# A change to a kernel

A Trainium2 kernel in raw Bass for eight cores. Each change is traced through the code before it is run; then its result is given, and at the end why.

## The inputs

From the reference program:

~~~python
kernel_name = 'mk_prb_d1_jaxref_1024_a4d800'
def setup_inputs(seed: int = 0):
    np.random.seed(seed)
    _w = jnp.asarray
    def _L0_attn_setup():
        import jax, jax.numpy as jnp
        import numpy as np
        B, S, H = (2, 8192, 1024)
        NUM_HEADS = 16
        HEAD_DIM = H // NUM_HEADS
        KERNEL = 7
        DILATION = 1
        SCALE = 1.0 / np.sqrt(HEAD_DIM)
        key = jax.random.key(seed)
        ks = jax.random.split(key, 9)
        init = 0.02
        return {'hidden_states': jax.random.normal(ks[0], (B, S, H), dtype=jnp.float32), 'w_q': jax.random.normal(ks[1], (H, H), dtype=jnp.float32) * init, 'b_q': jnp.zeros((H,), dtype=jnp.float32), 'w_k': jax.random.normal(ks[2], (H, H), dtype=jnp.float32) * init, 'b_k': jnp.zeros((H,), dtype=jnp.float32), 'w_v': jax.random.normal(ks[3], (H, H), dtype=jnp.float32) * init, 'b_v': jnp.zeros((H,), dtype=jnp.float32), 'w_o': jax.random.normal(ks[4], (H, H), dtype=jnp.float32) * init, 'b_o': jnp.zeros((H,), dtype=jnp.float32)}
    _L0_attn_in = _L0_attn_setup()
    def _L0_ffn_setup():
        import jax, jax.numpy as jnp
        import numpy as np
        EPS = 1e-05
        @jax.custom_vjp
        def ste_quantize(w):
            scale = jnp.maximum(jnp.mean(jnp.abs(w)), EPS)
            return jnp.clip(jnp.round(w / scale), -1.0, 1.0)
        def _ste_fwd(w):
            return (ste_quantize(w), None)
        def _ste_bwd(_, g):
            return (g,)
        ste_quantize.defvjp(_ste_fwd, _ste_bwd)
        key = jax.random.key(seed)
        k1, k2 = jax.random.split(key)
        x = jax.random.normal(k1, (8, 8192, 1024), dtype=jnp.float32)
        weight = jax.random.normal(k2, (1024, 1024), dtype=jnp.float32) * 0.02
        return {'x': x, 'weight': weight}
    _L0_ffn_in = _L0_ffn_setup()
    _d = {
        "L0_attn_hidden_states": _L0_attn_in["hidden_states"],
        "L0_attn_w_q": _L0_attn_in["w_q"],
        "L0_attn_b_q": _L0_attn_in["b_q"],
        "L0_attn_w_k": _L0_attn_in["w_k"],
        "L0_attn_b_k": _L0_attn_in["b_k"],
        "L0_attn_w_v": _L0_attn_in["w_v"],
        "L0_attn_b_v": _L0_attn_in["b_v"],
        "L0_attn_w_o": _L0_attn_in["w_o"],
        "L0_attn_b_o": _L0_attn_in["b_o"],
        "L0_ffn_weight": _L0_ffn_in["weight"],
    }
    _x0 = _d["L0_attn_hidden_states"]
    _d["L0_attn_hidden_states"] = jax.random.normal(jax.random.fold_in(jax.random.key(seed), 1), (2, 16384, 1024), dtype=_x0.dtype)
    del _x0
    return _d
~~~

## The kernel

This version passes the check below.

~~~python
import contextlib
import ml_dtypes
import numpy as np
import concourse.bass as bass
import concourse.mybir as mybir
from concourse.bass_utils import run_bass_kernel_spmd
F32 = mybir.dt.float32
BF16 = mybir.dt.bfloat16
AF = mybir.ActivationFunctionType
ALU = mybir.AluOpType
AX = mybir.AxisListType
H = 1024
NH = 16
NC = 8
OWN = 4096
TQ = 122
KW = 128
NW = 34
BW = 4
NB = (NW + BW - 1) // BW
BQ = BW * TQ
BK = BQ + KW - TQ
NL = 33
NO = OWN // KW
RT = 5
RC = RT * KW
AR = 2 * KW
ROWS = NL * KW
NEG = -1.0e30
def nwin(b):
    return min(BW, NW - BW * b)
def own_rows(i):
    return min(TQ, OWN - TQ * i)
def queries(b):
    return min(BQ, OWN - BQ * b)
def first_tile(b):
    return BQ * b // KW
def last_tile(b):
    return (TQ * (BW * b + nwin(b)) + KW - TQ - 1) // KW
def out_block(t):
    return min(b for b in range(NB) if first_tile(b) <= t and t + 1 <= last_tile(b))
def out_step(t):
    return (KW * t + KW - 1) // TQ
class Queues:
    def __init__(self):
        self.items = {e: [] for e in ("sync", "gpsimd", "tensor", "vector", "scalar")}
        self.count = {}
        self.point = {}
        self.seen = {e: {} for e in self.items}
    def do(self, eng, f, key=None):
        sem = None
        if key is not None:
            sem = eng
            self.count[sem] = self.count.get(sem, 0) + 1
            self.point[key] = (sem, self.count[sem])
        self.items[eng].append((f, sem, 1))
    def dma(self, eng, slot, f, key):
        self.count[slot] = self.count.get(slot, 0) + 16
        self.point[key] = (slot, self.count[slot])
        self.items[eng].append((f, slot, 16))
    def need(self, eng, *keys):
        for key in keys:
            sem, value = self.point[key]
            if self.seen[eng].get(sem, 0) < value:
                self.seen[eng][sem] = value
                self.items[eng].append((None, sem, value))
def build_program():
    nc = bass.Bass("TRN2", target_bir_lowering=False)
    x_h = nc.dram_tensor("x", [ROWS, H], F32, kind="ExternalInput").ap()
    w_h = {n: nc.dram_tensor(n, [H, H], F32, kind="ExternalInput").ap()
           for n in ("wq", "wk", "wv", "wo", "wft")}
    bias_h = nc.dram_tensor("bias", [128, 24], F32, kind="ExternalInput").ap()
    bo_h = nc.dram_tensor("bo", [128, H], F32, kind="ExternalInput").ap()
    id_h = nc.dram_tensor("idm", [128, 128], BF16, kind="ExternalInput").ap()
    mk_h = nc.dram_tensor("mk", [128, 3 * KW], F32, kind="ExternalInput").ap()
    out_h = nc.dram_tensor("out", [OWN, H], F32, kind="ExternalOutput").ap()
    q = Queues()
    NX, NR, NP = 3, 4, 3
    tile_of = {out_step(t): t for t in range(NO)}
    slots = (["cm", "cb", "ci", "bo"] + [f"{n}{k}{j}" for n in ("wq", "wk", "wv", "wo") for k in range(2) for j in range(2)] + [f"x{k}" for k in range(5)] + [f"r{k}" for k in range(NR)]
             + [f"o{k}" for k in range(NR)] + [f"t{k}{j}" for k in range(3) for j in range(RT)] + [f"te{k}" for k in range(2)]
             + [f"f{k}" for k in range(8)])
    with contextlib.ExitStack() as st:
        def sb(name, cols, dt):
            return st.enter_context(nc.sbuf_tensor(name, [128, cols], dt))
        def ps(name, cols=1024, dt=F32):
            return st.enter_context(nc.psum_tensor(name, [128, cols], dt))
        w_b = {n: sb(n + "_b", 8 * H, BF16) for n in ("wq", "wk", "wv", "wo", "wft")}
        xnt = [sb(f"xnt{k}", 8 * RC, BF16) for k in range(3)]
        qt = [sb(f"qt{k}", 8 * BQ + 8, BF16) for k in range(2)]
        kt = [sb(f"kt{k}", 8 * BK, BF16) for k in range(2)]
        v_sb = [sb(f"v{k}", H, BF16) for k in range(2)]
        x_sb = [sb(f"x{k}", H, F32) for k in range(NX)]
        xn = [sb(f"xn{k}", H, BF16) for k in range(2)]
        sm = [sb(f"sm{k}", 8 * KW, F32) for k in range(2)]
        en = [sb(f"en{k}", 8 * KW, BF16) for k in range(2)]
        et2 = sb("et", 2 * H, BF16)
        et = [et2[:, H * k:H * k + H] for k in range(2)]
        idm = sb("idm_sb", 128, BF16)
        att = sb("att", 8 * AR, BF16)
        xr = [sb(f"xr{k}", H, F32) for k in range(NR)]
        brow = sb("brow", H, F32)
        mk = sb("mk_sb", 3 * KW, F32)
        bias = sb("bias_sb", 24, F32)
        bq8 = sb("bq8", 8, F32)
        bvb = sb("bvb", 8 * 128, BF16)
        ones = sb("ones", 128, F32)
        cst = sb("cst", 4, F32)
        bst = [sb(f"bst{k}", 12, F32) for k in range(2)]
        mv = [sb(f"mv{k}", 4, F32) for k in range(2)]
        nmx = [sb(f"nmx{k}", 8, F32) for k in range(2)]
        den = [sb(f"den{k}", 8, F32) for k in range(2)]
        rec = [sb(f"rec{k}", 8, F32) for k in range(2)]
        wab = sb("wab", 16, F32)
        p_p, p_s, p_f = ps("p_p", 512 * NP), ps("p_s"), ps("p_f")
        p_a = ps("p_a", 512)
        p_t = [p_a[:, :].bitcast(BF16), p_f[:, 0:512].bitcast(BF16)]
        wf32 = ([xr[k][:, :] for k in range(NR)]
                + [xnt[2][:, 2 * H * k:2 * H * k + 2 * H].bitcast(F32) for k in range(2)]
                + [et2[:, :].bitcast(F32), att[:, :].bitcast(F32)])
        sems = {n: st.enter_context(nc.semaphore("s_" + n))
                for n in ["sync", "gpsimd", "tensor", "vector", "scalar"] + slots}
        block = st.enter_context(nc.Block())
        def rows_of(b, c, row, n):
            lo = c * RC + row - KW * first_tile(b)
            return xnt[b % 3][:, lo:lo + n]
        def weight_load(n, half, parts=(0, 1)):
            cols = slice(512 * half, 512 * half + 512)
            for k in parts:
                q.dma("gpsimd", f"{n}{half}{k}", lambda e, k=k: e.dma_start(
                    w_b[n][:, 4 * k * H:(4 * k + 4) * H].rearrange("p (c n) -> p c n", c=4, n=H)[:, :, cols],
                    w_h[n][512 * k:512 * k + 512, cols].rearrange("(c p) n -> p c n", c=4, p=128)),
                    ("w", n, half, k))
        def weight(n, half):
            return [("w", n, half, k) for k in range(2)]
        def constant_load():
            q.dma("sync", "cb", lambda e: e.dma_start(bias[:, :], bias_h[:, :]), "bias")
            q.dma("sync", "cm", lambda e: e.dma_start(mk[:, :], mk_h[:, :]), "mk")
        def consts():
            q.do("vector", lambda e: e.memset(ones[:, :], 1.0))
            q.do("vector", lambda e: e.memset(cst[:, 0:1], 1e-5))
            for k in range(2):
                q.do("vector", lambda e, k=k: e.memset(en[k][:, :], 0.0), "en0")
            for k in range(2):
                q.do("vector", lambda e, k=k: e.memset(qt[k][:, 8 * BQ:8 * BQ + 8], 0.0), "qt0")
            q.do("vector", lambda e: e.memset(cst[:, 1:2], -0.5), "cst")
        def bias_forms():
            q.need("vector", "bias")
            q.do("vector", lambda e: e.tensor_scalar_mul(bq8[:, :], bias[:, 0:8], 0.125), "bq8")
            q.do("vector", lambda e: e.tensor_copy(
                bvb[:, :].rearrange("p (c n) -> p c n", c=8, n=128),
                bias[:, 16:24][:, :, None].broadcast_to([128, 8, 128])), "bvb")
        def x_at(r):
            return {3: sm[0], 4: sm[1]}.get(r, x_sb[r % NX])
        def x_load(r):
            if r >= 5:
                q.need("sync", ("xn", {6: 0, 7: 1}.get(r, r - NX)))
            q.dma("sync", f"x{r % 5}", lambda e: e.dma_start(
                x_at(r)[:, :], x_h[KW * r:KW * r + KW, :]), ("x", r))
        def stats(r):
            xs, bs, m = x_at(r), bst[r % 2], mv[r % 2]
            q.need("vector", ("x", r), "cst")
            for k in range(2):
                q.do("vector", lambda e, k=k: e.bn_stats(
                    bs[:, 6 * k:6 * k + 6], xs[:, 512 * k:512 * k + 512]), ("bst", r, k))
            q.need("vector", ("bst", r, 1))
            if r >= 2:
                q.need("vector", ("xn", r - 2))
            q.do("vector", lambda e: e.bn_aggr(m[:, 0:2], bs[:, 0:12]), ("mv", r))
        def rstd(r):
            m = mv[r % 2]
            q.need("scalar", ("mv", r))
            q.do("scalar", lambda e: e.activation(
                m[:, 2:3], m[:, 1:2], AF.Ln, bias=cst[:, 0:1]), ("ln", r))
            q.need("scalar", ("ln", r))
            q.do("scalar", lambda e: e.activation(
                m[:, 3:4], m[:, 2:3], AF.Exp, scale=cst[:, 1:2]), ("rstd", r))
        def normalise(r):
            xs, m, xo = x_at(r), mv[r % 2], xn[r % 2]
            q.need("vector", ("rstd", r))
            if r >= 2:
                q.need("vector", *xn_read[r - 2])
            q.do("vector", lambda e: e.tensor_scalar(
                xo[:, :], xs[:, :], m[:, 0:1], m[:, 3:4], ALU.subtract, ALU.mult), ("xn", r))
        xn_read = {r: [] for r in range(NL)}
        def region_free(eng, b):
            if b == 2:
                q.need(eng, ("ternk", 4), ("ternk", 5))
            if b >= 3:
                t = max(t for t in range(NO) if out_block(t) == b - 3)
                q.need(eng, ("f", t), ("v", BW * (b - 3) + BW - 1), ("qk", b - 3))
        def region_at(b, r):
            lo = KW * (r - first_tile(b))
            return xnt[b % 3][:, :].rearrange("p (c n) -> p c n", c=8, n=RC)[:, :, lo:lo + KW]
        def xn_by_dma(b, r):
            q.need("sync", ("xn", r))
            region_free("sync", b)
            q.dma("sync", f"t{b % 3}{r - first_tile(b)}", lambda e: e.dma_start_transpose(region_at(b, r), xn[r % 2][:, :]),
                  ("xnt", b, r))
            xn_read[r].append(("xnt", b, r))
        t_last = {}
        def xn_by_pe(r, *blocks):
            q.need("tensor", ("xn", r), "idm")
            if r >= 2:
                q.need("tensor", t_last[r - 2])
            for c in range(8):
                q.do("tensor", lambda e, c=c: e.transpose(
                    p_t[r % 2][:, KW * c:KW * c + KW], xn[r % 2][:, 128 * c:128 * c + 128], idm[:, :]),
                    ("txn", r) if c == 7 else None)
            xn_read[r].append(("txn", r))
            for b in blocks:
                q.need("scalar", ("txn", r))
                q.do("scalar", lambda e, b=b: e.copy(
                    region_at(b, r), p_t[r % 2].rearrange("p (c n) -> p c n", c=8, n=KW)), ("xnt", b, r))
                t_last[r] = ("xnt", b, r)
        jobs = [0]
        def next_bank():
            n = jobs[0]
            jobs[0] += 1
            if n >= NP:
                q.need("tensor", ("pev", n - NP))
            return n, p_p[:, 512 * (n % NP):512 * (n % NP) + 512]
        def tiles_of(b):
            return range(first_tile(b), last_tile(b) + 1)
        def q_job(b, c):
            n, bank = next_bank()
            m = queries(b)
            q.need("tensor", *weight("wq", c // 4), *[("xnt", b, r) for r in tiles_of(b)])
            for k in range(8):
                q.do("tensor", lambda e, k=k: e.matmul(
                    bank[:, 0:m],
                    w_b["wq"][:, k * H + 128 * c:k * H + 128 * c + 128],
                    rows_of(b, k, BQ * b + 3, m),
                    start=(k == 0), stop=(k == 7)), ("pj", n) if k == 7 else None)
            q.need("scalar", ("pj", n), "bq8")
            if b >= 2:
                q.need("scalar", ("s", BW * (b - 2) + BW - 1, 1))
            q.do("scalar", lambda e: e.activation(
                qt[b % 2][:, c * BQ:c * BQ + m], bank[:, 0:m], AF.Identity,
                bias=bq8[:, c:c + 1], scale=0.125), ("pev", n))
            q.point[("q", b, c)] = q.point[("pev", n)]
        def k_job(b, c, by="vector"):
            n, bank = next_bank()
            m = queries(b) + KW - TQ
            q.need("tensor", *weight("wk", c // 4), *[("xnt", b, r) for r in tiles_of(b)])
            for k in range(8):
                q.do("tensor", lambda e, k=k: e.matmul(
                    bank[:, 0:m],
                    w_b["wk"][:, k * H + 128 * c:k * H + 128 * c + 128],
                    rows_of(b, k, BQ * b, m),
                    start=(k == 0), stop=(k == 7)), ("pj", n) if k == 7 else None)
            q.point[("qk", b)] = q.point[("pj", n)]
            q.need(by, ("pj", n), "bias")
            if b >= 2:
                q.need(by, ("s", BW * (b - 2) + BW - 1, 1))
            to = kt[b % 2][:, c * BK:c * BK + m]
            if by == "vector":
                q.do("vector", lambda e: e.tensor_scalar(
                    to, bank[:, 0:m], bias[:, 8 + c:9 + c], None, ALU.add), ("pev", n))
            else:
                q.do("scalar", lambda e: e.activation(
                    to, bank[:, 0:m], AF.Identity, bias=bias[:, 8 + c:9 + c]), ("pev", n))
            q.point[("k", b, c)] = q.point[("pev", n)]
        v_open = {}
        def v_job(i, jh):
            b, w = divmod(i, BW)
            n, bank = next_bank()
            q.need("tensor", *weight("wv", jh), *[("xnt", b, r) for r in tiles_of(b)])
            for k in range(8):
                q.do("tensor", lambda e, k=k: e.matmul(
                    bank, rows_of(b, k, TQ * i, KW),
                    w_b["wv"][:, k * H + 512 * jh:k * H + 512 * jh + 512],
                    start=(k == 0), stop=(k == 7)), ("pj", n) if k == 7 else None)
            if jh == 1:
                q.point[("v", i)] = q.point[("pj", n)]
            v_open[(i, jh)] = (n, bank)
        def v_evict(i, jh):
            n, bank = v_open.pop((i, jh))
            q.need("scalar", ("pj", n))
            if i >= 2:
                q.need("scalar", ("av", i - 2, 1))
            q.do("scalar", lambda e: e.copy(v_sb[i % 2][:, 512 * jh:512 * jh + 512], bank), ("pev", n))
            q.point[("vsb", i, jh)] = q.point[("pev", n)]
        def scores(i, hf):
            b, w = divmod(i, BW)
            q.need("tensor", "qt0")
            for c in range(4 * hf, 4 * hf + 4):
                q.need("tensor", ("q", b, min(c + 1, 7)), ("k", b, c))
            if i >= 1 or hf:
                q.need("tensor", ("sadd", i, 0) if hf else ("sadd", i - 1, 1))
            for c in range(4 * hf, 4 * hf + 4):
                for par in range(2):
                    col = 512 * par + KW * (c % 4)
                    rows = slice(64 * par, 64 * par + 64)
                    q.do("tensor", lambda e, c=c, col=col, rows=rows: e.matmul(
                        p_s[:, col:col + KW],
                        qt[b % 2][rows, c * BQ + w * TQ:c * BQ + w * TQ + KW],
                        kt[b % 2][rows, c * BK + w * TQ:c * BK + w * TQ + KW],
                        start=True, stop=True),
                        ("s", i, hf) if (c % 4 == 3 and par == 1) else None)
        def heads(t, n=TQ):
            return t[0:n, :].rearrange("p (h n) -> p h n", h=8, n=KW)
        def mask_max(i, hf):
            mt = 0 if i == 0 else (2 if i == NW - 1 else 1)
            q.need("vector", ("s", i, hf), "mk")
            if i >= 1:
                q.need("vector", ("en", i - 1, hf))
            q.do("vector", lambda e: e.tensor_tensor(
                heads(sm[hf]), heads(p_s),
                mk[0:TQ, KW * mt:KW * mt + KW][:, None, :].broadcast_to([TQ, 8, KW]),
                ALU.add), ("sadd", i, hf))
            q.need("vector", ("sadd", i, hf))
            if i >= 1:
                q.need("vector", ("exp", i - 1, hf))
            q.do("vector", lambda e: e.tensor_reduce(
                nmx[hf][0:TQ, :], heads(sm[hf]), AX.X, ALU.max, negate=True), ("nmx", i, hf))
        def exps(i, hf, of=range(8)):
            q.need("scalar", ("nmx", i, hf))
            if i >= 1:
                q.need("scalar", ("rec", i - 1, hf))
            for h in of:
                q.do("scalar", lambda e, h=h: e.activation(
                    sm[hf][0:TQ, KW * h:KW * h + KW], sm[hf][0:TQ, KW * h:KW * h + KW], AF.Exp,
                    bias=nmx[hf][0:TQ, h:h + 1], accum_out=den[hf][0:TQ, h:h + 1]),
                    ("exp", i, hf) if h == 7 else None)
        def weights(i, hf):
            q.need("vector", ("exp", i, hf))
            q.do("vector", lambda e: e.reciprocal(rec[hf][0:TQ, :], den[hf][0:TQ, :]), ("rec", i, hf))
            q.need("vector", ("rec", i, hf))
            if i >= 1:
                q.need("vector", ("et", i - 1, hf))
            else:
                q.need("vector", "en0")
            q.do("vector", lambda e: e.tensor_tensor(
                heads(en[hf]), heads(sm[hf]),
                rec[hf][0:TQ, :][:, :, None].broadcast_to([TQ, 8, KW]), ALU.mult), ("en", i, hf))
        def e_transpose(i, hf):
            q.need("sync", ("en", i, hf), ("av", i - 1, hf) if i >= 1 else ("ternk", 6))
            q.dma("sync", f"te{hf}", lambda e: e.dma_start_transpose(
                et[hf].rearrange("p (h n) -> p h n", h=8, n=KW), en[hf][:, :]), ("et", i, hf))
        def att_v(i, hf):
            q.need("tensor", ("et", i, hf), ("vsb", i, hf))
            if i >= 1 or hf:
                q.need("tensor", ("att", i, 0) if hf else ("att", i - 1, 1))
            for c in range(4):
                for par in range(2):
                    col, h = TQ * c, 4 * par + c
                    q.do("tensor", lambda e, c=4 * hf + c, par=par, col=col, h=h: e.matmul(
                        p_a[64 * par:64 * par + 64, col:col + TQ],
                        v_sb[i % 2][:, 128 * c + 64 * par:128 * c + 64 * par + 64],
                        et[hf][:, KW * h:KW * h + TQ],
                        start=True, stop=True), ("av", i, hf) if (c == 3 and par == 1) else None)
        def att_evict(i, hf):
            n = own_rows(i)
            q.need("scalar", ("av", i, hf))
            if i == 0:
                q.need("scalar", ("ternk", 7))
            if TQ * i + n > AR:
                q.need("scalar", ("o", (TQ * i + n - 1 - AR) // KW))
            done = 0
            while done < n:
                at = (TQ * i + done) % AR
                m = min(n - done, AR - at)
                q.do("scalar", lambda e, done=done, at=at, m=m: e.activation(
                    att[:, :].rearrange("p (c n) -> p c n", c=8, n=AR)[:, 4 * hf:4 * hf + 4, at:at + m],
                    p_a[:, 0:4 * TQ].rearrange("p (c n) -> p c n", c=4, n=TQ)[:, :, done:done + m],
                    AF.Copy, scale=wab[:, 13:14]), ("att", i, hf))
                done += m
        def p_out(t):
            return p_s if t == NO - 1 else p_f
        def f_proj(t):
            b = out_block(t)
            acc = p_out(t)
            q.need("tensor", "wft", *[("xnt", b, r) for r in (t, t + 1)])
            if t == NO - 1:
                q.need("tensor", ("sadd", NW - 1, 1))
            elif t >= 1:
                q.need("tensor", ("out", t - 1))
            for k in range(8):
                for jh in range(2):
                    q.do("tensor", lambda e, k=k, jh=jh: e.matmul(
                        acc[:, 512 * jh:512 * jh + 512], rows_of(b, k, KW * t + 3, KW),
                        w_b["wft"][:, k * H + 512 * jh:k * H + 512 * jh + 512],
                        start=(k == 0), stop=False), ("f", t) if (k == 7 and jh == 1) else None)
        def o_proj(t):
            i = out_step(t)
            acc = p_out(t)
            q.need("tensor", *weight("wo", 0), *weight("wo", 1), ("att", i, 0))
            order = [(k, jh) for k in range(8) for jh in range(2)]
            if t == NO - 1:
                order = [(k, jh) for kh in range(2) for jh in range(2) for k in range(4 * kh, 4 * kh + 4)]
            for k, jh in order:
                if (k, jh) == (4, 0):
                    q.need("tensor", ("att", i, 1))
                lo = k * AR + KW * t % AR
                q.do("tensor", lambda e, k=k, jh=jh, lo=lo: e.matmul(
                    acc[:, 512 * jh:512 * jh + 512], att[:, lo:lo + KW],
                    w_b["wo"][:, k * H + 512 * jh:k * H + 512 * jh + 512],
                    start=False, stop=(k == 7)), ("oh", t, jh) if k == 7 else None)
            q.point[("o", t)] = q.point[("oh", t, 1)]
        def xr_load(t):
            q.need("sync", ("st", t - NR) if t >= NR else ("ternk", t))
            q.dma("sync", f"r{t % NR}", lambda e: e.dma_start(
                xr[t % NR][:, :], x_h[3 + KW * t:3 + KW * t + KW, :]), ("xr", t))
        def xr_bias(t):
            q.need("gpsimd", ("xr", t), "brow")
            q.do("gpsimd", lambda e: e.tensor_tensor(
                xr[t % NR][:, :], xr[t % NR][:, :], brow[:, :], ALU.add), ("xrb", t))
        def out_add(t):
            q.need("vector", ("o", t), ("xrb", t))
            q.do("vector", lambda e: e.scalar_tensor_tensor(
                xr[t % NR][:, :], p_f[:, :], wab[:, 12:13], xr[t % NR][:, :], ALU.mult, ALU.add),
                ("out", t))
        def store(t):
            q.need("sync", ("out", t))
            q.dma("sync", f"o{t % NR}", lambda e: e.dma_start(
                out_h[KW * t:KW * t + KW, :], xr[t % NR][:, :]), ("st", t))
        def wf_load(k):
            q.dma("sync", f"f{k}", lambda e: e.dma_start(
                wf32[k], w_h["wft"][128 * k:128 * k + 128, :]), ("wf", k))
        def wf_abs(k, by):
            q.need(by, ("wf", k))
            if by == "vector":
                q.do("vector", lambda e: e.tensor_reduce(
                    wab[:, k:k + 1], wf32[k], AX.X, ALU.add, apply_absolute_value=True), ("wabs", k))
            else:
                q.do("scalar", lambda e: e.activation(
                    w_b["wft"][:, k * H:(k + 1) * H], wf32[k], AF.Abs, accum_out=wab[:, k:k + 1]),
                    ("wabs", k))
        def wf_sum():
            q.need("vector", *[("wabs", k) for k in range(8)])
            q.do("vector", lambda e: e.tensor_reduce(
                wab[:, 8:9], wab[:, 0:8], AX.X, ALU.add), "wsum")
        def wf_scale():
            q.need("tensor", "wsum", t_last[7])
            q.do("tensor", lambda e: e.matmul(
                p_f[:, 0:1], ones[:, :], wab[:, 8:9], start=True, stop=True), "wtot")
            q.need("vector", "wtot")
            q.do("vector", lambda e: e.tensor_scalar(
                wab[:, 9:10], p_f[:, 0:1], 1.0 / (H * H), 1e-5, ALU.mult, ALU.max), "wscale")
            q.need("vector", "wscale")
            q.do("vector", lambda e: e.tensor_scalar_mul(wab[:, 12:13], wab[:, 9:10], -1.0), "wneg")
            q.need("vector", "wneg")
            q.do("vector", lambda e: e.reciprocal(wab[:, 13:14], wab[:, 12:13]))
            q.do("vector", lambda e: e.tensor_scalar_mul(wab[:, 10:11], wab[:, 9:10], 0.5))
            q.do("vector", lambda e: e.tensor_scalar_mul(wab[:, 11:12], wab[:, 9:10], -0.5), "wthr")
        def wf_tern(j, k):
            up = w_b["wft"][:, k * H:(k + 1) * H]
            dn = brow[:, 512 * (j % 2):512 * (j % 2) + 512].bitcast(BF16)
            q.need("vector", "wthr")
            if j >= 2:
                q.need("vector", ("tern", j - 2))
            q.do("vector", lambda e: e.tensor_scalar(
                dn, wf32[k], wab[:, 10:11], None, ALU.is_gt), ("wup", k))
            q.need("vector", ("wup", k))
            q.do("vector", lambda e: e.scalar_tensor_tensor(
                up, wf32[k], wab[:, 11:12], dn, ALU.is_lt, ALU.subtract), ("tern", j))
            q.point["wft"] = q.point[("ternk", k)] = q.point[("tern", j)]
        def bias_half(jh):
            n, bank = next_bank()
            q.need("tensor", *weight("wo", jh), "bvb")
            for k in range(8):
                q.do("tensor", lambda e, k=k: e.matmul(
                    bank, bvb[:, 128 * k:128 * k + 128],
                    w_b["wo"][:, k * H + 512 * jh:k * H + 512 * jh + 512],
                    start=(k == 0), stop=(k == 7)), ("pj", n) if k == 7 else None)
            q.need("vector", ("pj", n), "bo")
            q.do("vector", lambda e: e.tensor_tensor(
                brow[:, 512 * jh:512 * jh + 512], bank, brow[:, 512 * jh:512 * jh + 512],
                ALU.add), ("pev", n))
            q.point["brow"] = q.point[("pev", n)]
        def bias_row():
            bias_half(0)
            bias_half(1)
        x_load(0)
        q.dma("sync", "ci", lambda e: e.dma_start(idm[:, :], id_h[:, :]), "idm")
        for r in (1, 2, 3):
            x_load(r)
        constant_load()
        q.need("gpsimd", ("x", 0))
        weight_load("wq", 0)
        weight_load("wq", 1)
        q.need("sync", ("w", "wq", 0, 1))
        x_load(4)
        consts()
        stats(0)
        rstd(0)
        for r in range(1, 4):
            stats(r)
            normalise(r - 1)
            rstd(r)
            xn_by_pe(r - 1, 0)
        bias_forms()
        normalise(3)
        xn_by_pe(3, 0, 1)
        for r in (5, 6, 7):
            x_load(r)
        q.need("gpsimd", ("x", 5))
        weight_load("wk", 0)
        q.need("sync", ("w", "wk", 0, 0))
        for k in range(8):
            wf_load(k)
        q.need("gpsimd", ("wf", 4))
        weight_load("wk", 1)
        weight_load("wv", 0)
        weight_load("wv", 1)
        weight_load("wo", 0)
        weight_load("wo", 1)
        for c in range(8):
            q_job(0, c)
            if 3 <= c <= 6:
                stats(c + 1)
                rstd(c + 1)
                if c >= 4:
                    normalise(c)
            if 5 <= c <= 6:
                xn_by_pe(c - 1, 1)
        normalise(7)
        for r in range(8, 8 + NX):
            x_load(r)
        xn_by_pe(6, 1)
        xn_by_pe(7, 1)
        for c in range(8):
            q_job(1, c)
        for k in range(8):
            wf_abs(k, "vector")
        wf_sum()
        for c in range(4):
            k_job(0, c, "scalar")
        wf_scale()
        terns = list(enumerate((6, 7, 4, 5, 0, 1, 2, 3)))
        def some_terns(lo, hi):
            for j, k in terns[lo:hi]:
                wf_tern(j, k)
        some_terns(0, 1)
        k_job(1, 0, "scalar")
        scores(0, 0)
        mask_max(0, 0)
        some_terns(1, 2)
        stats(8)
        some_terns(2, 4)
        k_job(1, 1, "scalar")
        for c in range(4, 8):
            exps(0, 0, range(2 * c - 8, 2 * c - 6))
            k_job(0, c, "scalar")
        rstd(8)
        weights(0, 0)
        k_job(1, 2, "scalar")
        scores(0, 1)
        mask_max(0, 1)
        some_terns(4, 6)
        for c in range(3, 6):
            k_job(1, c, "scalar")
            exps(0, 1, ((0, 1), (2, 3, 4), (5, 6, 7))[c - 3])
        weights(0, 1)
        v_job(0, 0)
        v_evict(0, 0)
        v_job(0, 1)
        v_evict(0, 1)
        k_job(1, 6, "scalar")
        e_transpose(0, 0)
        e_transpose(0, 1)
        def stats_of_step(s):
            b = 2 + s // BW
            r = first_tile(b) + 1 + s % BW if b < NB else NL
            return r if b < NB and r <= last_tile(b) else None
        def layer_norm_step(s):
            b, r = 2 + s // BW, stats_of_step(s)
            if r is not None:
                normalise(r)
                if s % BW == 0:
                    xn_by_dma(b, r - 1)
                xn_by_dma(b, r)
                if r + NX < NL:
                    x_load(r + NX)
        def output_step(s):
            before = tile_of.get(s - 1)
            if before is not None:
                out_add(before)
                store(before)
        for s in range(NW):
            b, w = divmod(s, BW)
            n = s + 1
            t = tile_of.get(s)
            after = stats_of_step(s + 1)
            qk = b >= 1 and b + 1 < NB
            if qk or n == NW:
                output_step(s)
                layer_norm_step(s)
            if qk:
                for c in (2 * w, 2 * w + 1):
                    q_job(b + 1, c)
                    k_job(b + 1, c)
            if n < NW:
                scores(n, 0)
                mask_max(n, 0)
                if s == 0:
                    some_terns(6, 7)
                if s == 1:
                    layer_norm_step(0)
                    stats(stats_of_step(1))
                    rstd(stats_of_step(1))
                v_job(n, 0)
                v_evict(n, 0)
                if qk:
                    exps(n, 0)
                v_job(n, 1)
                v_evict(n, 1)
                if s == 0:
                    k_job(1, 7, "scalar")
                if not qk:
                    output_step(s)
                scores(n, 1)
                mask_max(n, 1)
                if not qk and s >= 1:
                    layer_norm_step(s)
            if t is not None and t + 2 < NO and t >= 1:
                xr_load(t + 2)
            if t is not None and t >= 1:
                xr_bias(t)
            if after is not None and s >= 1:
                stats(after)
            if qk and n < NW:
                weights(n, 0)
            att_v(s, 0)
            att_evict(s, 0)
            if not qk and n < NW:
                exps(n, 0)
                weights(n, 0)
            if s == 0:
                some_terns(7, 8)
            if n < NW:
                e_transpose(n, 0)
            if t is not None:
                f_proj(t)
            if n < NW:
                exps(n, 1, range(4))
            att_v(s, 1)
            att_evict(s, 1)
            if n < NW:
                exps(n, 1, range(4, 8))
            if after is not None and s >= 1:
                rstd(after)
            if n < NW:
                weights(n, 1)
                e_transpose(n, 1)
            if s == 0:
                q.need("sync", "wft")
                q.dma("sync", "bo", lambda e: e.dma_start(brow[:, :], bo_h[:, :]), "bo")
                for k in range(3):
                    xr_load(k)
            if t == 0:
                bias_row()
                xr_bias(0)
            if t is not None:
                o_proj(t)
        t = NO - 1
        for jh in range(2):
            cols = slice(512 * jh, 512 * jh + 512)
            q.need("vector", ("oh", t, jh), ("xrb", t))
            q.do("vector", lambda e, cols=cols: e.scalar_tensor_tensor(
                xr[t % NR][:, cols], p_out(t)[:, cols], wab[:, 12:13], xr[t % NR][:, cols],
                ALU.mult, ALU.add), ("outh", jh))
            q.need("sync", ("outh", jh))
            q.dma("sync", f"o{t % NR}", lambda e, cols=cols: e.dma_start(
                out_h[KW * t:KW * t + KW, cols], xr[t % NR][:, cols]), ("st", t))
        for t in range(NO - NR, NO):
            q.need("sync", ("st", t))
        def run(e, items):
            for f, sem, n in items:
                if f is None:
                    e.wait_ge(sems[sem], n)
                elif sem is None:
                    f(e)
                else:
                    f(e).then_inc(sems[sem], n)
        @block.sync
        def _(e):
            run(e, q.items["sync"])
        @block.gpsimd
        def _(e):
            run(e, q.items["gpsimd"])
        @block.tensor
        def _(e):
            run(e, q.items["tensor"])
        @block.vector
        def _(e):
            run(e, q.items["vector"])
        @block.scalar
        def _(e):
            run(e, q.items["scalar"])
    return nc
def make_masks(core):
    t = np.arange(128)[:, None]
    j = np.arange(KW)[None, :]
    band = (j >= t) & (j <= t + 6)
    m = np.stack([band, band, band])
    half = NC // 2
    if core % half == 0:
        m[0][:, :3] = False
    if core % half == half - 1:
        m[2][:, OWN + 3 - TQ * (NW - 1):] = False
    add = np.where(m, np.float32(0.0), np.float32(NEG)).astype(np.float32)
    return np.ascontiguousarray(add.transpose(1, 0, 2).reshape(128, 3 * KW))
def kernel(L0_attn_hidden_states, L0_attn_w_q, L0_attn_b_q, L0_attn_w_k, L0_attn_b_k,
           L0_attn_w_v, L0_attn_b_v, L0_attn_w_o, L0_attn_b_o, L0_ffn_weight):
    x = np.ascontiguousarray(np.asarray(L0_attn_hidden_states, dtype=np.float32).reshape(-1, H))
    n_tok = x.shape[0]
    assert n_tok == NC * OWN
    xp = np.concatenate([np.zeros((3, H), np.float32), x,
                         np.zeros((ROWS - OWN - 3, H), np.float32)], axis=0)
    def vec(b):
        return np.asarray(b, np.float32).reshape(8, 128).T
    shared = {
        "wq": np.ascontiguousarray(L0_attn_w_q, dtype=np.float32),
        "wk": np.ascontiguousarray(L0_attn_w_k, dtype=np.float32),
        "wv": np.ascontiguousarray(L0_attn_w_v, dtype=np.float32),
        "wo": np.ascontiguousarray(L0_attn_w_o, dtype=np.float32),
        "wft": np.ascontiguousarray(np.asarray(L0_ffn_weight, np.float32).T),
        "bias": np.ascontiguousarray(np.concatenate(
            [vec(L0_attn_b_q), vec(L0_attn_b_k), vec(L0_attn_b_v)], axis=1)),
        "bo": np.ascontiguousarray(np.broadcast_to(
            np.asarray(L0_attn_b_o, np.float32).reshape(1, H), (128, H))),
    }
    nc = build_program()
    in_maps = []
    for c in range(NC):
        in_maps.append({**shared, "idm": np.eye(128).astype(ml_dtypes.bfloat16), "x": np.ascontiguousarray(xp[c * OWN:c * OWN + ROWS]),
                        "mk": make_masks(c)})
    res = run_bass_kernel_spmd(nc, in_maps, core_ids=list(range(NC)))
    out = np.concatenate([r["out"] for r in res.results], axis=0)
    return out.reshape(2, n_tok // 2, H).astype(np.float32)
~~~

## The check

Each version is built for the chip and then run in the instruction-level simulator with its race detector on. The run must end, and the outputs must be finite and agree with the reference within bounds. A version can fail by a data race, a semaphore race, a deadlock, NaN or inf, wrong values, a read of memory that it has not written, or a refusal by the build. The simulator fills memory that was never written with NaN and refuses most reads of bytes that still belong to an earlier tile.

## Change 1, to the kernel above

~~~diff
--- before.py
+++ after.py
@@ -27,6 +27,7 @@
 AR = 2 * KW
 ROWS = NL * KW
 NEG = -1.0e30
+LAST = ((0, 512), (512, 256), (768, 256))
 def nwin(b):
     return min(BW, NW - BW * b)
 def own_rows(i):
@@ -366,38 +367,37 @@
                     p_a[:, 0:4 * TQ].rearrange("p (c n) -> p c n", c=4, n=TQ)[:, :, done:done + m],
                     AF.Copy, scale=wab[:, 13:14]), ("att", i, hf))
                 done += m
-        def p_out(t):
-            return p_s if t == NO - 1 else p_f
-        def f_proj(t):
+        def pieces(t):
+            if t < NO - 1:
+                return [(512 * k, 512, p_f[:, 512 * k:512 * k + 512]) for k in range(2)]
+            return [(col, n, p_p[:, 512 * k:512 * k + n]) for k, (col, n) in enumerate(LAST)]
+        def f_proj(t, ks=range(8)):
             b = out_block(t)
-            acc = p_out(t)
             q.need("tensor", "wft", *[("xnt", b, r) for r in (t, t + 1)])
             if t == NO - 1:
-                q.need("tensor", ("sadd", NW - 1, 1))
+                q.need("tensor", *[("pev", jobs[0] - k) for k in range(1, NP + 1)])
             elif t >= 1:
                 q.need("tensor", ("out", t - 1))
-            for k in range(8):
-                for jh in range(2):
-                    q.do("tensor", lambda e, k=k, jh=jh: e.matmul(
-                        acc[:, 512 * jh:512 * jh + 512], rows_of(b, k, KW * t + 3, KW),
-                        w_b["wft"][:, k * H + 512 * jh:k * H + 512 * jh + 512],
-                        start=(k == 0), stop=False), ("f", t) if (k == 7 and jh == 1) else None)
+            for k in ks:
+                for col, n, acc in pieces(t):
+                    q.do("tensor", lambda e, k=k, col=col, n=n, acc=acc: e.matmul(
+                        acc, rows_of(b, k, KW * t + 3, KW),
+                        w_b["wft"][:, k * H + col:k * H + col + n],
+                        start=(k == 0), stop=False), ("f", t) if (k == 7 and col + n == H) else None)
         def o_proj(t):
             i = out_step(t)
-            acc = p_out(t)
             q.need("tensor", *weight("wo", 0), *weight("wo", 1), ("att", i, 0))
-            order = [(k, jh) for k in range(8) for jh in range(2)]
+            order = [(k, p) for k in range(8) for p in pieces(t)]
             if t == NO - 1:
-                order = [(k, jh) for kh in range(2) for jh in range(2) for k in range(4 * kh, 4 * kh + 4)]
-            for k, jh in order:
-                if (k, jh) == (4, 0):
+                order = [(k, p) for kh in (range(4), range(4, 8)) for p in pieces(t) for k in kh]
+            for k, (col, n, acc) in order:
+                if k == 4 and col == 0:
                     q.need("tensor", ("att", i, 1))
                 lo = k * AR + KW * t % AR
-                q.do("tensor", lambda e, k=k, jh=jh, lo=lo: e.matmul(
-                    acc[:, 512 * jh:512 * jh + 512], att[:, lo:lo + KW],
-                    w_b["wo"][:, k * H + 512 * jh:k * H + 512 * jh + 512],
-                    start=False, stop=(k == 7)), ("oh", t, jh) if k == 7 else None)
-            q.point[("o", t)] = q.point[("oh", t, 1)]
+                q.do("tensor", lambda e, k=k, col=col, n=n, acc=acc, lo=lo: e.matmul(
+                    acc, att[:, lo:lo + KW], w_b["wo"][:, k * H + col:k * H + col + n],
+                    start=False, stop=(k == 7)), ("oc", t, col) if k == 7 else None)
+            q.point[("o", t)] = q.point[("oc", t, order[-1][1][0])]
         def xr_load(t):
             q.need("sync", ("st", t - NR) if t >= NR else ("ternk", t))
             q.dma("sync", f"r{t % NR}", lambda e: e.dma_start(
@@ -587,10 +587,13 @@
             if qk or n == NW:
                 output_step(s)
                 layer_norm_step(s)
-            if qk:
+            def projections():
                 for c in (2 * w, 2 * w + 1):
                     q_job(b + 1, c)
                     k_job(b + 1, c)
+            late = qk and t is None and w < BW - 1
+            if qk and not late:
+                projections()
             if n < NW:
                 scores(n, 0)
                 mask_max(n, 0)
@@ -622,6 +625,8 @@
                 stats(after)
             if qk and n < NW:
                 weights(n, 0)
+            if t == NO - 1:
+                f_proj(t, range(4))
             att_v(s, 0)
             att_evict(s, 0)
             if not qk and n < NW:
@@ -631,8 +636,10 @@
                 some_terns(7, 8)
             if n < NW:
                 e_transpose(n, 0)
+            if late:
+                projections()
             if t is not None:
-                f_proj(t)
+                f_proj(t, range(4, 8) if t == NO - 1 else range(8))
             if n < NW:
                 exps(n, 1, range(4))
             att_v(s, 1)
@@ -655,13 +662,13 @@
             if t is not None:
                 o_proj(t)
         t = NO - 1
-        for jh in range(2):
-            cols = slice(512 * jh, 512 * jh + 512)
-            q.need("vector", ("oh", t, jh), ("xrb", t))
-            q.do("vector", lambda e, cols=cols: e.scalar_tensor_tensor(
-                xr[t % NR][:, cols], p_out(t)[:, cols], wab[:, 12:13], xr[t % NR][:, cols],
-                ALU.mult, ALU.add), ("outh", jh))
-            q.need("sync", ("outh", jh))
+        for col, n, acc in pieces(t):
+            cols = slice(col, col + n)
+            q.need("vector", ("oc", t, col), ("xrb", t))
+            q.do("vector", lambda e, cols=cols, acc=acc: e.scalar_tensor_tensor(
+                xr[t % NR][:, cols], acc, wab[:, 12:13], xr[t % NR][:, cols],
+                ALU.mult, ALU.add), ("outc", col))
+            q.need("sync", ("outc", col))
             q.dma("sync", f"o{t % NR}", lambda e, cols=cols: e.dma_start(
                 out_h[KW * t:KW * t + KW, cols], xr[t % NR][:, cols]), ("st", t))
         for t in range(NO - NR, NO):
~~~

### Trace

1. The hunks in order.
- `LAST`: three column pieces (0,512), (512,256), (768,256).
- `pieces(t)` replaces `p_out`: for t<31 the two banks of `p_f`; for t=31 `p_p[:, 0:512]`, `p_p[:, 512:768]`, `p_p[:, 1024:1280]`.
- `f_proj`: takes `ks`; for t=31 the wait on `("sadd", 33, 1)` becomes waits on the last three `pev` keys.
- `o_proj`: order over pieces; key `oh` becomes `("oc", t, col)`.
- Main loop: `projections()` is deferred when `late`.
- `f_proj(31, range(4))` is issued before `att_v(33, 0)`, and `range(4, 8)` after it.
- Epilogue: three adds and three stores on semaphore `o3`.

2. Constants. NB=9, NO=32, NW=34. `out_step(t)=(128t+127)//122` gives 1 for t=0, 2 for t=1, 19 for t=18 (2431//122), 20 for t=19 (2559//122), 22 for t=20 (2687//122), 33 for t=31 (4095//122). The 32 tiles fill steps 1 to 33 except 21, so `t is None` at s=0 and s=21. `qk` needs 1≤b≤7. s=0 has b=0, so `late` holds only at s=21: b=5, w=1, w<3. There `projections()` issues q_job and k_job for block 6, c=2,3. It is called within the trip that defines it, so b and w are current.

3. Does every key needed at s=21 exist when `q.need` looks it up? `scores(22, hf)` has b=5 and needs `("q",5,·)`, `("k",5,·)`, recorded in steps 16 to 19. Block 6 is first read by `scores(24,0)` at s=23, where w=3 and the projections are not late; c=2,3 were recorded at s=21, c=4,5 at s=22, c=6,7 at the top of s=23. `region_free` in `layer_norm_step(21)` has block 2+5=7 and needs `("qk",4)`, long recorded. Later `("qk",6)` is set by the last k_job of block 6 at s=23, unchanged. No lookup fails.

4. Bank rotation at s=21. Job count: the prologue has 8+8 q_jobs, 8 k_jobs of block 0, 7 of block 1 and 2 v_jobs, 33 in all. s=0 adds 3, s=1 adds 2 plus 2 from `bias_row`, s=2 and s=3 add 2 each: 44. Steps 4 to 31 add 6 each: 212. s=32 adds 2: 214. Before s=21 the count is 44+17·6=146. New order: v_job 146, 147 (banks 2, 0), then q 148, k 149, q 150, k 151 (banks 1, 2, 0, 1). `next_bank` waits on `("pev", n-3)`: 146 needs 143 (k_job of s=20), 149 needs 146, 150 needs 147, 151 needs 148. Each v_job is followed at once by `v_evict`, so 146 and 147 are recorded before the projections. Every bank is refilled only after its evacuation increments.

5. Can the later position form a cycle? Every `need` names a key whose instruction was appended earlier in the single Python order, and each queue holds its items in that same order. The earliest unexecuted item overall therefore waits only on finished items, so no circular wait can arise. On the tensor queue the projections now sit after `att_v(21,0)`; on scalar, q evacuations follow `att_evict(21,0)`; on vector, k evacuations follow `weights(22,0)`. All their producers precede them.

6. Buffers of the late jobs. They write `qt[0]`, `kt[0]` (6%2) after `("s", 19, 1)`, the last score of block 4; `scores(22,·)` reads `qt[1]`, `kt[1]`. They read `xnt[0]` after `("xnt",6,r)` for r in 22..26 (2928//128=22, (122·28+5)//128=26), written in steps 16 to 19. The next writer of `xnt[0]` would be block 9, which does not exist. The transpose in `layer_norm_step(21)` goes to `xnt[1]`. Nothing overlaps.

7. `f_proj` for t=31, first call at s=33. `jobs[0]`=214, so it needs pev 213, 212, 211: banks 0, 2, 1. 212 and 213 are `v_evict(33,·)` on scalar; 211 is job order at s=31 (projections 206 to 209, v_jobs 210, 211), also scalar. Earlier readers of those banks: 208 to 210 were waited on by the tensor queue in `next_bank` for 211 to 213. No job follows, since s=33 has `qk` false and n=NW. All three banks are free. `out_block(31)`: first_tile(8)=30, last_tile(8)=(122·34+5)//128=32; b=7 has last tile (122·32+5)//128=30, too small, so b=8. `("xnt",8,31)` and `("xnt",8,32)` come from steps 24 and 25. `rows_of` offset is 3968+3−3840=131, ending at 259 ≤ 640. The dropped wait on `sadd` guarded `p_s`, which t=31 no longer touches.

8. Accumulation groups. The Trainium skill, page "PSUM — Partial Sum Buffer", states that a first matmul clears the written-bits of the whole bank on the quadrants it writes and that two groups open at once in one bank and quadrant cannot both start with a first matmul. `p_p` columns 0, 512 and 1024 start three separate 512-column banks, so each piece has its own. `start=(k == 0)` fires once per piece in the first call. Between the calls `att_v(33,0)` writes with `start=True` into `p_a`, another bank; scalar reads `p_a` meanwhile and vector reads `p_f` for `out_add(30)`. The second call, k=4..7, adds. `att_v(33,1)` again touches only `p_a`. Each output is 128 partitions by at most 512 fp32, inside one bank. Key `("f",31)` is set at k=7, col 768+256=1024; `region_free` only asks for tiles of blocks up to 5.

9. `o_proj(31)`. Order: k=0..3 for each piece, then k=4..7 for each piece. The first entry with k≥4 is k=4, col 0, where `("att",33,1)` is awaited before any read of `att` chunks 4 to 7. `lo = k·256 + 3968%256 = k·256+128`. `stop` falls at k=7 per piece with keys col 0, 512, 768. For t<31 the order is k-major, k=4 col 0 comes first among k≥4, and `order[-1][1][0]`=512 is the last matmul, so `("o",t)` is the final increment as `out_add` and `att_evict` require. The Trainium skill, page "TensorE: Matmul & The Clock Gate", states that matmuls complete in program order, so the k=7 increment covers the earlier matmuls of its bank. The f key for t<31 has col+n=1024 at col 512.

10. Epilogue. Vector reads bank 0 after `("oc",31,0)` while the tensor engine still writes banks 1 and 2; then bank 1 after `("oc",31,512)` while bank 2 is written. No bank is shared. `acc` shapes [128,512], [128,256], [128,256] match `cols`, all of it written by matmuls; one PSUM input per instruction. The adds write disjoint columns of `xr[3]`, after `("xrb",31)`, and each store reads its own columns after `("outc", col)`. The pieces cover 0 to 1024.

11. Semaphore `o3`. Stores for t=3,7,…,27 bring it to 112. `("st",27)`=112 is awaited on sync in `xr_load(31)`, before the three new stores are issued. They raise it to 128, 144, 160; `("st",31)` is overwritten each time, and the only wait is the final one for 160. The Trainium skill, page "DMA: Bandwidth & Descriptors", warns that a partial count on a shared semaphore can be filled by a later DMA; 160 is the full total, reached only when all three have landed.

12. Weighing. No step reached a fault: keys resolve, banks rotate under waits, groups stay in separate banks, and no allocation grows. The riskiest new access is `f_proj(31)` writing the three `p_p` banks, closed by the evacuations that `q.need("tensor", *[("pev", jobs[0] - k) for k in range(1, NP + 1)])` names. The version is expected to pass.

Verdict before the run: it passes the check (chance of passing: 91 in 100).

### Result

The version passed the check. It also gave the right result on a Trainium2 chip.

## Why change 1 passed

A near version failed with a data race:

~~~text
PsumBankConflict: PSUM bank conflict (core 0): DVE READ(p_s) and the earlier PE WRITE(p_s) both use PSUM bank 4, partitions 0-31, and nothing orders them: the earlier instruction is PE instruction #3893 and engine DVE is only synchronized with PE instructions through #3889.
Prior Instruction I-4863 :  PE Matmult out=[dt.float32@p_s_set+768:[[1024, 128], [1, 256]]] in=[dt.bfloat16@wo_b_set+7936:[[8192, 128], [1, 256]], dt.bfloat16@att_set+1920:[[2048, 128], [1, 128]]] start_tensor_calc=False stop_tensor_calc=True tile_size=(128, 128) tile_position=(0, 0)  update:S[s_tensor]++1
[cut]
~~~

From that version to this one:

~~~diff
--- before.py
+++ after.py
@@ -368,38 +368,35 @@
                     AF.Copy, scale=wab[:, 13:14]), ("att", i, hf))
                 done += m
-        def p_out(t):
-            return p_s if t == NO - 1 else p_f
+        def pieces(t):
+            if t < NO - 1:
+                return [(512 * k, 512, p_f[:, 512 * k:512 * k + 512]) for k in range(2)]
+            return [(col, n, p_p[:, 512 * k:512 * k + n]) for k, (col, n) in enumerate(LAST)]
         def f_proj(t, ks=range(8)):
             b = out_block(t)
-            acc = p_out(t)
             q.need("tensor", "wft", *[("xnt", b, r) for r in (t, t + 1)])
             if t == NO - 1:
-                q.need("tensor", ("sadd", NW - 1, 1))
+                q.need("tensor", *[("pev", jobs[0] - k) for k in range(1, NP + 1)])
             elif t >= 1:
                 q.need("tensor", ("out", t - 1))
             for k in ks:
-                for jh in range(2):
-                    q.do("tensor", lambda e, k=k, jh=jh: e.matmul(
-                        acc[:, 512 * jh:512 * jh + 512], rows_of(b, k, KW * t + 3, KW),
-                        w_b["wft"][:, k * H + 512 * jh:k * H + 512 * jh + 512],
-                        start=(k == 0), stop=False), ("f", t) if (k == 7 and jh == 1) else None)
+                for col, n, acc in pieces(t):
+                    q.do("tensor", lambda e, k=k, col=col, n=n, acc=acc: e.matmul(
+                        acc, rows_of(b, k, KW * t + 3, KW),
+                        w_b["wft"][:, k * H + col:k * H + col + n],
+                        start=(k == 0), stop=False), ("f", t) if (k == 7 and col + n == H) else None)
         def o_proj(t):
             i = out_step(t)
-            acc = p_out(t)
             q.need("tensor", *weight("wo", 0), *weight("wo", 1), ("att", i, 0))
-            order = [(k, 512 * jh, 512) for k in range(8) for jh in range(2)]
+            order = [(k, p) for k in range(8) for p in pieces(t)]
             if t == NO - 1:
-                order = ([(k, 512 * jh, 512) for jh in range(2) for k in range(4)]
-                         + [(k, col, n) for col, n in LAST for k in range(4, 8)])
-            for k, col, n in order:
+                order = [(k, p) for kh in (range(4), range(4, 8)) for p in pieces(t) for k in kh]
+            for k, (col, n, acc) in order:
                 if k == 4 and col == 0:
                     q.need("tensor", ("att", i, 1))
                 lo = k * AR + KW * t % AR
-                q.do("tensor", lambda e, k=k, col=col, n=n, lo=lo: e.matmul(
-                    acc[:, col:col + n], att[:, lo:lo + KW],
-                    w_b["wo"][:, k * H + col:k * H + col + n],
-                    start=False, stop=(k == 7 and (col + n) % 512 == 0)),
-                    ("oc", t, col) if k == 7 else None)
-            q.point[("o", t)] = q.point[("oc", t, order[-1][1])]
+                q.do("tensor", lambda e, k=k, col=col, n=n, acc=acc, lo=lo: e.matmul(
+                    acc, att[:, lo:lo + KW], w_b["wo"][:, k * H + col:k * H + col + n],
+                    start=False, stop=(k == 7)), ("oc", t, col) if k == 7 else None)
+            q.point[("o", t)] = q.point[("oc", t, order[-1][1][0])]
         def xr_load(t):
             q.need("sync", ("st", t - NR) if t >= NR else ("ternk", t))
@@ -666,9 +663,9 @@
                 o_proj(t)
         t = NO - 1
-        for col, n in LAST:
+        for col, n, acc in pieces(t):
             cols = slice(col, col + n)
             q.need("vector", ("oc", t, col), ("xrb", t))
-            q.do("vector", lambda e, cols=cols: e.scalar_tensor_tensor(
-                xr[t % NR][:, cols], p_out(t)[:, cols], wab[:, 12:13], xr[t % NR][:, cols],
+            q.do("vector", lambda e, cols=cols, acc=acc: e.scalar_tensor_tensor(
+                xr[t % NR][:, cols], acc, wab[:, 12:13], xr[t % NR][:, cols],
                 ALU.mult, ALU.add), ("outc", col))
             q.need("sync", ("outc", col))
~~~

The weakest place is the epilogue of tile 31, where VectorE adds one piece while TensorE still writes the next. It holds because `p_p[:, 512 * k:512 * k + n]` gives each piece of `LAST` its own bank, so the wait on `("oc", t, col)` covers every TensorE write to the bank being read.

The near version kept all pieces in `p_s`, written as `acc[:, col:col + n]` and read as `p_out(t)[:, cols]`. Pieces (512,256) and (768,256) shared one bank, bank 4 in the message. The prior matmul writes `p_s_set+768` from `wo_b_set+7936` = 7·1024+768 and `att_set+1920` = 7·256+128: k=7 of the last piece. VectorE was synchronized through #3889 and this is #3893, four instructions later: the gap is the matmuls k=4..7 of that piece. The message names the reader as a VectorE read of `p_s` in bank 4, with its instruction cut. The add for col 0 reads the other bank and the add for col 768 waits for this very matmul, which leaves the add for col 512, whose only wait on TensorE is `("oc", t, 512)`.

The rule comes from the Trainium skill, "PSUM — Partial Sum Buffer", and the message agrees: two engines on one bank and quadrant collide even at disjoint columns. The original kernel read 512-column halves, whole banks. The added `pev` keys name the last evacuations of the `p_p` banks; TensorE's earlier waits for `("att", 32, 0)` and `("att", 32, 1)` already cover them.

The trace in hindsight. The forecast was right. Steps 8 and 10 decided it: the pieces start at `p_p` columns 0, 512 and 1024, three banks, so VectorE reads one bank while TensorE writes others. Step 12 named the `pev` wait as the riskiest place; the near version's run failed instead on the bank sharing that step 10 closed. The pass, with the right result on the chip, bears out the late projections at s=21, the split `f_proj(31)` and the final wait for 160 on `o3`. No step rested on left-out lines.

To carry over. When a PSUM accumulator is cut into pieces narrower than 512 fp32 so that evacuation starts early, map each piece to its bank and check that the reader's wait covers every TensorE write to that bank, not only to its own columns.
